# Propagation sweep: one gathered group per TensorE visit, with the visit, fold and feature schedule respaced

A Trainium2 kernel in raw Bass, reviewed for correctness before it was run.

## The reference

~~~python
import numpy as np
import jax
import jax.numpy as jnp
def _softmax(x, axis=-1):
    return jax.nn.softmax(x, axis=axis)
def _gelu(x):
    return jax.nn.gelu(x, approximate=True)
def _silu(x):
    return jax.nn.silu(x)
def _sigmoid(x):
    return jax.nn.sigmoid(x)
def _layernorm(x, axis=-1, eps=1e-05):
    m = jnp.mean(x, axis=axis, keepdims=True)
    v = jnp.var(x, axis=axis, keepdims=True)
    return (x - m) / jnp.sqrt(v + eps)
def _scatter_add(tgt, idx, src, axis=0):
    return tgt.at[idx].add(src)
def _segment_sum(src, seg, n):
    return jax.ops.segment_sum(src, seg, n)
kernel_name = 'mk_gnn_preln_d2_gnn_r8_b7bef5'
def setup_inputs(seed: int=0):
    np.random.seed(seed)
    _w = jnp.asarray
    def _rec_inputs():
        import jax
        import jax.numpy as jnp
        _gk = jax.random.key(seed)
        x = -0.0009044 + 1 * jax.random.normal(jax.random.fold_in(_gk, 1), (12500, 32), jnp.float32)
        src = jax.random.randint(jax.random.fold_in(_gk, 2), (200000,), 0, 12500, jnp.int32)
        dst = jax.random.randint(jax.random.fold_in(_gk, 3), (200000,), 0, 12500, jnp.int32)
        _o = jnp.argsort(dst, stable=True)
        src = src[_o]
        dst = dst[_o]
        edge_attr_16 = 0.000196303 + 1.00016 * jax.random.normal(jax.random.fold_in(_gk, 12), (200000, 16), jnp.float32)
        return (x, src, dst, edge_attr_16)
    x, src, dst, edge_attr_16 = _rec_inputs()
    def _L0_gnn_setup():
        import jax, jax.numpy as jnp
        import numpy as np
        N = 6250
        E = 200000
        DN = 32
        DE = 16
        DI = DN + DE
        DH = 2 * DI
        def _linear_params(key, fan_in, fan_out, dtype=jnp.float32):
            k1, k2 = jax.random.split(key)
            bound = 1.0 / np.sqrt(fan_in)
            w = jax.random.uniform(k1, (fan_in, fan_out), dtype, -bound, bound)
            b = jax.random.uniform(k2, (fan_out,), dtype, -bound, bound)
            return (w, b)
        key = jax.random.key(seed)
        ks = jax.random.split(key, 7)
        x = jax.random.normal(ks[0], (N, DN), dtype=jnp.float32)
        edge_index = jax.random.randint(ks[1], (2, E), 0, N, dtype=jnp.int64)
        edge_attr = jax.random.normal(ks[2], (E, DE), dtype=jnp.float32)
        w1a, b1a = _linear_params(ks[3], DI, DH)
        w1b, b1b = _linear_params(ks[4], DH, DH)
        w2a, b2a = _linear_params(ks[5], DN + DH, DI)
        w2b, b2b = _linear_params(ks[6], DI, DN)
        return {'x': x, 'edge_index': edge_index, 'edge_attr': edge_attr, 'w1a': w1a, 'b1a': b1a, 'w1b': w1b, 'b1b': b1b, 'w2a': w2a, 'b2a': b2a, 'w2b': w2b, 'b2b': b2b}
    _L0_gnn_all = _L0_gnn_setup()
    _L0_gnn_in = {k: v for k, v in _L0_gnn_all.items() if k in ('w1a', 'b1a', 'w1b', 'b1b', 'w2a', 'b2a', 'w2b', 'b2b')}
    del _L0_gnn_all
    def _L1_gnn_setup():
        import jax, jax.numpy as jnp
        import numpy as np
        N_NODES = 12500
        N_EDGES = 200000
        D_FEAT = 32
        K = 10
        ALPHA = 0.1
        key = jax.random.key(seed)
        k1, k2, k3 = jax.random.split(key, 3)
        feat = jax.random.normal(k1, (N_NODES, D_FEAT), dtype=jnp.float32)
        src = jax.random.randint(k2, (N_EDGES,), 0, N_NODES, dtype=jnp.int64)
        dst = jax.random.randint(k3, (N_EDGES,), 0, N_NODES, dtype=jnp.int64)
        return {'feat': feat, 'src': src, 'dst': dst}
    _L1_gnn_all = _L1_gnn_setup()
    _L1_gnn_in = {k: v for k, v in _L1_gnn_all.items() if k in ()}
    del _L1_gnn_all
    return {'x': x, 'src': src, 'dst': dst, 'edge_attr_16': edge_attr_16, 'L0_gnn_w1a': _L0_gnn_in['w1a'], 'L0_gnn_b1a': _L0_gnn_in['b1a'], 'L0_gnn_w1b': _L0_gnn_in['w1b'], 'L0_gnn_b1b': _L0_gnn_in['b1b'], 'L0_gnn_w2a': _L0_gnn_in['w2a'], 'L0_gnn_b2a': _L0_gnn_in['b2a'], 'L0_gnn_w2b': _L0_gnn_in['w2b'], 'L0_gnn_b2b': _L0_gnn_in['b2b']}
def reference(x, src, dst, edge_attr_16, L0_gnn_w1a, L0_gnn_b1a, L0_gnn_w1b, L0_gnn_b1b, L0_gnn_w2a, L0_gnn_b2a, L0_gnn_w2b, L0_gnn_b2b):
    import jax
    import jax.numpy as jnp
    def _L0_gnn_ref(x, edge_index, edge_attr, w1a, b1a, w1b, b1b, w2a, b2a, w2b, b2b):
        import jax, jax.numpy as jnp
        import numpy as np
        N = 6250
        E = 200000
        DN = 32
        DE = 16
        DI = DN + DE
        DH = 2 * DI
        def _linear_params(key, fan_in, fan_out, dtype=jnp.float32):
            k1, k2 = jax.random.split(key)
            bound = 1.0 / np.sqrt(fan_in)
            w = jax.random.uniform(k1, (fan_in, fan_out), dtype, -bound, bound)
            b = jax.random.uniform(k2, (fan_out,), dtype, -bound, bound)
            return (w, b)
        row = edge_index[0]
        col = edge_index[1]
        h = jnp.concatenate([x[row], edge_attr], axis=1)
        h = jnp.maximum(h @ w1a + b1a, 0.0)
        h = h @ w1b + b1b
        s = jax.ops.segment_sum(h, col, num_segments=x.shape[0])
        cnt = jax.ops.segment_sum(jnp.ones((col.shape[0],), x.dtype), col, num_segments=x.shape[0])
        agg = s / jnp.maximum(cnt, 1.0)[:, None]
        h2 = jnp.concatenate([x, agg], axis=1)
        h2 = jnp.maximum(h2 @ w2a + b2a, 0.0)
        return h2 @ w2b + b2b
    def _L1_gnn_ref(feat, src, dst):
        import jax, jax.numpy as jnp
        import numpy as np
        N_NODES = 12500
        N_EDGES = 200000
        D_FEAT = 32
        K = 10
        ALPHA = 0.1
        n = feat.shape[0]
        ones = jnp.ones(src.shape[0], dtype=feat.dtype)
        out_deg = jax.ops.segment_sum(ones, src, num_segments=n)
        in_deg = jax.ops.segment_sum(ones, dst, num_segments=n)
        src_norm = jnp.clip(out_deg, 1.0, None) ** (-0.5)
        dst_norm = jnp.clip(in_deg, 1.0, None) ** (-0.5)
        feat0 = feat
        def step(f, _):
            f = f * src_norm[:, None]
            agg = jax.ops.segment_sum(f[src], dst, num_segments=n)
            f = agg * dst_norm[:, None]
            f = (1.0 - ALPHA) * f + ALPHA * feat0
            return (f, None)
        feat, _ = jax.lax.scan(step, feat, None, length=K)
        return feat
    edge_index = jnp.stack([src, dst])
    h = jnp.maximum(_layernorm(x, axis=-1), 0.0)
    x = x + _L0_gnn_ref(h, edge_index, edge_attr_16, L0_gnn_w1a, L0_gnn_b1a, L0_gnn_w1b, L0_gnn_b1b, L0_gnn_w2a, L0_gnn_b2a, L0_gnn_w2b, L0_gnn_b2b)
    h = jnp.maximum(_layernorm(x, axis=-1), 0.0)
    x = x + _L1_gnn_ref(h, src, dst)
    return x
_drawn_inputs = setup_inputs
def setup_inputs(seed=0):
    import zlib
    import numpy as np
    out = dict(_drawn_inputs(seed))
    spreads = {}
    factors = {'edge_attr_16': 8.0,
     'L0_gnn_w1a': 4.525,
     'L0_gnn_b1a': 8.0,
     'L0_gnn_b1b': 3.651,
     'L0_gnn_b2a': 2.701}
    for name, (base, spread) in spreads.items():
        noise = np.random.default_rng([zlib.crc32(name.encode()), seed]).standard_normal(out[name].shape)
        drawn = base * np.exp(spread * noise) if base else spread * noise
        out[name] = jnp.asarray(drawn.astype(out[name].dtype))
    for name, factor in factors.items():
        out[name] = (out[name] * factor).astype(out[name].dtype)
    return out
~~~

## The kernel before

This version passed the check below.

Parts that the change does not touch are left out, as marked.

~~~python
from contextlib import ExitStack
import concourse.bass as bass
from concourse import mybir
FP32 = mybir.dt.float32
BF16 = mybir.dt.bfloat16
FP16 = mybir.dt.float16
FP8 = mybir.dt.float8e3
U8 = mybir.dt.uint8
I32 = mybir.dt.int32
U16 = mybir.dt.uint16
ALU = mybir.AluOpType
ACT = mybir.ActivationFunctionType
AX = mybir.AxisListType
P = 128
N = 12500
E = 200000
DN = 32
DE = 16
DI = DN + DE
DH = 2 * DI
STEPS = 10
ALPHA = 0.1
EPS = 1e-5
J = -(-N // P)
NP = P * J
NL = N - P * (J - 1)
G = 16
T = 1568
EP = P * T
EL = E - (P - 1) * T
PAD_NODE = NP - 1
BITS = 7
ROUND = 12582912.0
ZB = 7
ZJ = J // ZB
ZW = ZJ * DN
SLOTS = 2
SPLITS = 3
WF = SPLITS * DN
AHEAD_GROUPS = 7
BATCH = 2 * AHEAD_GROUPS
STARTED, HALFWAY = 3, 4
KC = 14
CHUNKS = J // KC
WD = 4
WBITS = 2
WINDOWS = NP // WD
WG = P // WD
PAIRS = WD // 2
WC = PAIRS * J
HIGH = 256.0
UPPER = 16.0
UNIT = 64.0
COUNT_LIMIT = 16
TD = T + SLOTS * G
# ... lines 56 to 62 left out
class Dram:
    def __init__(self, nc):
        dram = lambda name, shape, dt=FP32: nc.dram_tensor(name, shape, dt).ap()
# ... lines 66 to 72 left out
class Kept:
    def __init__(self, nc, ctx, dram, tag):
        self.tag, self.dram = tag, dram
        sb = lambda name, shape, dt=FP32: ctx.enter_context(nc.sbuf_tensor(f"{name}_{tag}", shape, dt))
        self.banks = ctx.enter_context(nc.psum_tensor(f"banks_{tag}", [P, 8, 512], FP32))
        self.attrs_copied = ctx.enter_context(nc.semaphore(f"attrs_copied_{tag}"))
# ... lines 79 to 98 left out
class Edges:
    def __init__(self, nc, ctx, tag):
        sb = lambda name, shape, dt=FP32: ctx.enter_context(nc.sbuf_tensor(f"{name}_{tag}", shape, dt))
# ... lines 102 to 107 left out
class Rows:
    def __init__(self, nc, ctx, tag):
        self.rows = ctx.enter_context(nc.sbuf_tensor(f"rows_{tag}", [P, AHEAD_GROUPS, G, 64], FP32))
        self.gathered = [ctx.enter_context(nc.semaphore(f"gathered{r}_{tag}")) for r in range(AHEAD_GROUPS)]
# ... lines 112 to 118 left out
class Loads:
    def __init__(self, nc, ctx, tag):
        sem = lambda name: ctx.enter_context(nc.semaphore(f"{name}_{tag}"))
        self.x_in, self.ends_in, self.weights_in = sem("x_in"), sem("ends_in"), sem("weights_in")
def setup(nc, b, edges, ins):
    with ExitStack() as ctx:
        sem = lambda name: ctx.enter_context(nc.semaphore(f"{name}_{b.tag}"))
        sb = lambda name, shape, dt=FP32: ctx.enter_context(nc.sbuf_tensor(f"{name}_{b.tag}", shape, dt))
# ... lines 127 to 131 left out
        LOADS, EVEN = 19, 112
# ... lines 133 to 187 left out
def begin_loads(nc, b, edges, ins, loads):
    with ExitStack() as ctx:
        sem = lambda name: ctx.enter_context(nc.semaphore(f"{name}_{b.tag}"))
        x_filled, ends_filled, filled, iotas, ident_made = sem("x_filled"), sem("ends_filled"), sem("filled"), sem("iotas"), sem("ident_made")
        iota_i = ctx.enter_context(nc.sbuf_tensor(f"iota_int_{b.tag}", [P, P], I32))
        block = ctx.enter_context(nc.Block())
        EVEN = 112
# ... lines 195 to 247 left out
def layer_norm_relu(nc, b, tag, x_in=None):
    tag = f"{tag}_{b.tag}"
    with ExitStack() as ctx:
        done = ctx.enter_context(nc.semaphore(f"ln_done_{tag}"))
        rooted = ctx.enter_context(nc.semaphore(f"ln_rooted_{tag}"))
        mean = ctx.enter_context(nc.sbuf_tensor(f"ln_mean_{tag}", [P, J], FP32))
        var = ctx.enter_context(nc.sbuf_tensor(f"ln_var_{tag}", [P, J], FP32))
        term = ctx.enter_context(nc.sbuf_tensor(f"ln_newton_{tag}", [P, J], FP32))
        square = ctx.enter_context(nc.sbuf_tensor(f"ln_square_{tag}", [P, J * DN], FP32))
# ... lines 257 to 284 left out
def store_table(nc, b, tile):
    with nc.semaphore(f"table_stored_{b.tag}") as stored, nc.Block() as block:
# ... lines 287 to 290 left out
def degrees(nc, b, edges, sides):
    with ExitStack() as ctx:
        sem = lambda name: ctx.enter_context(nc.semaphore(f"{name}_{b.tag}"))
        sb = lambda name, shape, dt=FP32: ctx.enter_context(nc.sbuf_tensor(f"{name}_{b.tag}", shape, dt))
# ... lines 295 to 352 left out
def sorted_degrees(nc, b, edges, ins, overfull, ahead, loads, spare):
    PIECES, ROUNDS, TOP = 4, 4, 8
    W, KEPT = T // PIECES, ROUNDS * TOP
    LIST, SPAN = PIECES * KEPT, 512
    assert T % PIECES == 0 and W < SPAN and NP * SPAN < 1 << 24 and LIST % G == 0
    with ExitStack() as ctx:
        sem = lambda name: ctx.enter_context(nc.semaphore(f"sorted_{name}_{b.tag}"))
        sb = lambda name, shape, dt=FP32: ctx.enter_context(nc.sbuf_tensor(f"sorted_{name}_{b.tag}", shape, dt))
# ... lines 361 to 484 left out
def edge_sums(nc, b, edges, agg_tile, messages, s, tiles, third=None):
    idx, rows, turn, msg, part_hot, spread, w_third = tiles
    sums, work = b.banks, b.banks[:, ZB, :]
    sums_to = per_node(agg_tile[:, :], DH + 1) if messages else per_node(b.f[:, :])
    with nc.Block() as block:
        @block.gpsimd
# ... lines 491 to 519 left out
        def _(dve):
# ... lines 521 to 523 left out
            if messages:
                nc.vector.tensor_copy(w_third[:, :], b.w1a[:, bass.ds(third * DN, DN)]).then_inc(s["ones"], 1)
            dve.wait_ge(s["ones"], 3 if messages else 2)
            with dve.Fori(0, T // G) as i:
                nc.vector.tensor_copy(idx[:, :], edges.src[:, bass.ds(i * G, G)]).then_inc(s["idx_ready"], 1)
# ... lines 529 to 545 left out
            for z in range(ZB):
                to = (sums_to[:, z * ZJ:(z + 1) * ZJ, bass.ds(third * DN, DN)] if messages
                      else sums_to[:, z * ZJ:(z + 1) * ZJ, :])
                nc.vector.tensor_copy(to, sums[:, z, 0:ZW].rearrange("p (j d) -> p j d", d=DN)).then_inc(s["copied"], 1)
            dve.wait_ge(s["copied"], ZB)
# ... lines 551 to 581 left out
def node_mlp(nc, b, agg_tile):
    B, L = 2, 7
    assert J % (B * L) == 0
    with ExitStack() as ctx:
        tag = b.tag
        sem = lambda name: ctx.enter_context(nc.semaphore(f"mlp_{name}_{tag}"))
# ... lines 588 to 590 left out
        sb = lambda name, shape: ctx.enter_context(nc.sbuf_tensor(f"{name}_{tag}", shape, FP32))
# ... lines 592 to 596 left out
        TURN, MIX, HIDDEN, OUT = 0, 2, 4, 6
# ... lines 598 to 685 left out
GATHER_SEMS = ("idx_ready", "taken", "rows_ready", "attrs", "attrs_ready", "turned", "turn_read", "ones", "mixed", "mix_read", "used", "hot",
               "summed", "copied", "scaled", "stored")
def general_layers(nc, b, edges, agg_tile):
    with ExitStack() as ctx:
        s = {name: ctx.enter_context(nc.semaphore(f"any_{name}")) for name in GATHER_SEMS}
        counters = [s[name] for name in GATHER_SEMS]
        s["gathered"] = ctx.enter_context(nc.semaphore("any_gathered"))
        sb = lambda name, shape, dt=FP32: ctx.enter_context(nc.sbuf_tensor(f"any_{name}", shape, dt))
# ... lines 694 to 740 left out
def store_result(nc, b, out, x):
    with nc.semaphore(f"result_added_{b.tag}") as added, nc.semaphore(f"result_stored_{b.tag}") as stored, nc.Block() as block:
# ... lines 743 to 751 left out
def prepare_sorted(nc, b, edges, ins, kept, ahead, spare):
    same, cont, last_row, window_row, unsorted, overfull = kept
    with ExitStack() as ctx:
        sem = lambda name: ctx.enter_context(nc.semaphore(f"{name}_{b.tag}"))
        sb = lambda name, shape, dt=FP32: ctx.enter_context(nc.sbuf_tensor(f"{name}_{b.tag}", shape, dt))
# ... lines 757 to 860 left out
def messages_and_counts(nc, b, edges, same, window_row, tail, out_int, ahead):
    Q = 4
    QC, QW = G // Q, WG // Q
    LW = SLOTS * WG
    with ExitStack() as ctx:
        sem = lambda name: ctx.enter_context(nc.semaphore(f"{name}_{b.tag}"))
        sb = lambda name, shape, dt=FP32: ctx.enter_context(nc.sbuf_tensor(f"{name}_{b.tag}", shape, dt))
# ... lines 868 to 897 left out
        T_BANK, S_BANK, M_BANK, C_BANK = 0, 1, 2, (4, 5, 6, 7)
        KEYS_AT = 384
        n_loops, PAIRS_A_LOOP = J // BATCH, BATCH // SLOTS
        KEYS_AHEAD, ATTRS_AHEAD = AHEAD_GROUPS - 1, AHEAD_GROUPS - SLOTS
        KEY_STEPS, RUN_STEPS = 6, G + 1
        READS = WG // 4
        FILLS = 12
# ... lines 905 to 939 left out
        def _(sp):
# ... lines 941 to 943 left out
            def store_counts(s, slot):
                at = slice(slot, slot + 1) if isinstance(slot, int) else bass.ds(slot, 1)
                sp.dma_start(b.dram.counts[:, :, at, :, :].rearrange("k p a j c -> p k (a j c)"),
                             stage[:, s, :, :].rearrange("p (k j) c -> p k (j c)", k=CHUNKS)).then_inc(counts_out[s], 16)
            def store_sums(s, at):
                sp.dma_start(b.dram.running[:, bass.ds(at * G, G) if not isinstance(at, int) else slice(at * G, (at + 1) * G), :],
                             sums[:, s, :, :]).then_inc(sums_out[s], 16)
            def load_attrs(g, r):
                sp.dma_start(rows[:, r, :, DN:DI], attrs[:, bass.ds(g * G, G) if not isinstance(g, int) else slice(g * G, (g + 1) * G), :]) \
                    .then_inc(attrs_in[r], 16)
            def step(i, t):
# ... lines 955 to 981 left out
        def _(dve):
# ... lines 983 to 997 left out
            def add_run(s, g, c):
                if c == 0:
                    dve.wait_ge(mix_read, g * Q + 1)
                before = sums[:, s, c - 1, :] if c else carry[:, :]
                at = bass.ds(g * G + c, 1) if not isinstance(g, int) else slice(g * G + c, g * G + c + 1)
                dve.wait_ge(summed, g * RUN_STEPS + (c + 1))
                nc.vector.scalar_tensor_tensor(out=sums[:, s, c, :], in0=before, scalar=same[:, at], in1=sums[:, s, c, :],
# ... lines 1005 to 1008 left out
            with dve.Fori(0, n_loops) as i:
                for t in range(BATCH):
                    g, k, s, r = i * BATCH + t, i * PAIRS_A_LOOP + t // SLOTS, t % SLOTS, t % AHEAD_GROUPS
                    r_keys = t // SLOTS
                    if s == 0:
# ... lines 1014 to 1025 left out
                        for half in range(2):
                            of_half = lambda t: t[:, :].rearrange("p (r h) -> p h r", h=2)[:, half, :]
                            unit = UPPER if half else 1.0
                            nc.vector.tensor_scalar(of_half(weight), of_half(odd), unit * (HIGH - 1.0), unit, ALU.mult,
                                                    ALU.add).then_inc(local_made, 1)
# ... lines 1031 to 1160 left out
def nodes_of_runs(nc, b, edges, agg_tile, cont, last_row, tail, out_int, counted_edges, crowded, parts):
    C, Q, QD = 7, P // DN, DI // 2
    GROUPS, BLOCKS_IN = J // C, DH // DN + 2
    H_AT, HAS_AT = DH // DN, DH // DN + 1
    N_COLS = C * DN
    NORM_TILES, NORM_STEPS = 2 * C, 14 + 2 * SPLITS - 1
    SKEW = 2
    with ExitStack() as ctx:
        sem = lambda name: ctx.enter_context(nc.semaphore(f"run_{name}_{b.tag}"))
        sb = lambda name, shape, dt=FP32: ctx.enter_context(nc.sbuf_tensor(f"run_{name}_{b.tag}", shape, dt))
# ... lines 1171 to 1197 left out
        HIDDEN, OUT, FOLDED = 0, 4, 7
        GATHER_LEAD = 4
        taken = sem("taken")
        IN_AT, OUT_AT, BIAS_AT = 0, BLOCKS_IN * DI, BLOCKS_IN * DI + 2 * DN
# ... lines 1202 to 1211 left out
        def _(dve):
# ... lines 1213 to 1221 left out
            for fb in range(BLOCKS_IN):
                at = 0 if fb == H_AT else (DH if fb == HAS_AT else fb * DN)
                nc.vector.tensor_copy(pick_in[:, fb, :, :], b.ident[:, at:at + DN].unsqueeze(1).broadcast_to([P, Q, DN])).then_inc(made, 1)
            dve.wait_ge(made, 7 + BLOCKS_IN)
# ... lines 1226 to 1322 left out
                        nc.vector.tensor_tensor(fs, fs, to, ALU.subtract).then_inc(normed, 1)
                dve.wait_ge(normed, before + NORM_STEPS)
            for g in range(GROUPS + SKEW):
                if g < GROUPS:
                    form(g)
                if g >= SKEW:
                    add(g - SKEW)
                    if (g - SKEW) % 2:
                        normalise((g - SKEW) // 2)
            dve.wait_ge(out_added, GROUPS)
        @block.scalar
        def _(act):
            act.wait_ge(w_turned, 1)
            nc.scalar.copy(w1b_t[:, :], ps[0:DH, FOLDED, 0:DH + 1]).then_inc(w_kept, 1)
            act.wait_ge(w_folded, 1)
            nc.scalar.copy(w_agg[:, :], ps[0:DH + 1, FOLDED, P:P + DI]).then_inc(folded_kept, 1)
            act.wait_ge(placed, 1)
            for q in range(Q):
                on = slice(q * DN, (q + 1) * DN)
                nc.scalar.copy(w_in[on, :, :, q * DN:q * DN + QD],
                               ps[on, FOLDED, IN_AT:OUT_AT].rearrange("p (f h d) -> p f h d", h=2, d=QD)).then_inc(placed_kept, 1)
                nc.scalar.copy(w_out[on, :, on], ps[on, FOLDED, OUT_AT:BIAS_AT].rearrange("p (h d) -> p h d", d=DN)).then_inc(placed_kept, 1)
            nc.scalar.copy(bias[:, :], ps[:, FOLDED, BIAS_AT:BIAS_AT + 2]).then_inc(placed_kept, 1)
            act.wait_ge(placed_kept, 2 * Q + 1)
            act.wait_ge(out_read, 13)
            nc.scalar.sqrt(b.src_norm[:, :], b.out_cap[:, :]).then_inc(out_rooted, 1)
            def rectify(g):
                if g >= 2:
                    act.wait_ge(out_made, g - 1)
                act.wait_ge(hidden, g + 1)
                for half in range(2):
                    nc.scalar.activation(mid[:, g % 2, half, :], ps[:, HIDDEN + 2 * (g % 2) + half, 0:N_COLS], ACT.Relu,
                                         bias=bias[:, half:half + 1]).then_inc(hidden_read, 1)
            for g in range(GROUPS + SKEW):
                if g >= SKEW and (g - SKEW) % 2:
                    k = (g - SKEW) // 2
                    act.wait_ge(normed, k * NORM_STEPS + 6)
                    nc.scalar.sqrt(mean[:, :], var[:, :]).then_inc(rooted, 1)
                if g < GROUPS:
                    rectify(g)
        @block.tensor
        def _(pe):
            nc.tensor.transpose(ps[0:DH, FOLDED, 0:DH + 1], b.w1b[:, :], b.ident[0:DH + 1, 0:DH + 1]).then_inc(w_turned, 1)
            pe.wait_ge(w_kept, 1)
            nc.tensor.matmul(ps[0:DH + 1, FOLDED, P:P + DI], w1b_t[:, :], b.w2a_agg[:, :], start=True, stop=True).then_inc(w_folded, 1)
            pe.wait_ge(folded_kept, 1)
            pe.wait_ge(made, 13 + BLOCKS_IN)
            for fb in range(BLOCKS_IN):
                rows, of = (DN, b.w2a_h[:, :]) if fb == H_AT else (DH + 1, w_agg[:, :])
                nc.tensor.matmul(ps[:, FOLDED, IN_AT + fb * DI:IN_AT + (fb + 1) * DI],
                                 pick_in[0:rows, fb, :, :].rearrange("p q d -> p (q d)"), of, start=True, stop=True)
            for half in range(2):
                pick = pick_mid[0:65, half, :, :].rearrange("p q d -> p (q d)")
                nc.tensor.matmul(ps[:, FOLDED, OUT_AT + half * DN:OUT_AT + (half + 1) * DN], pick, b.w2b[0:65, :], start=True, stop=True)
                last = nc.tensor.matmul(ps[:, FOLDED, BIAS_AT + half:BIAS_AT + half + 1], pick, bias_of[0:65, :], start=True, stop=True)
            last.then_inc(placed, 1)
            for third in range(DH // DN):
                pe.wait_ge(spread_made, third + 1)
                for z in range(ZB):
                    if third:
                        pe.wait_ge(carry_kept, (third - 1) * ZB + z + 1)
                    last = nc.tensor.matmul(ps[:, z, 0:ZW], end_hot[:, :], carry_rows[third % 2][:, z * ZW:(z + 1) * ZW], start=True, stop=True)
                last.then_inc(carried, 1)
            pe.wait_ge(carry_kept, (DH // DN) * ZB)
            pe.wait_ge(placed_kept, 2 * Q + 1)
            def hide(g):
                pe.wait_ge(turned, g + 1)
                for half in range(2):
                    for fb in range(BLOCKS_IN):
                        last = nc.tensor.matmul(ps[:, HIDDEN + 2 * (g % 2) + half, 0:N_COLS], w_in[:, fb, half, :],
                                                feats_t[:, g % 2, fb, :, :].rearrange("p t d -> p (t d)"),
                                                start=(fb == 0), stop=(fb == BLOCKS_IN - 1))
                last.then_inc(hidden, 1)
            def put_out(g):
                pe.wait_ge(hidden_read, 2 * (g + 1))
                if g >= 2:
                    pe.wait_ge(out_turned, g - 1)
                for half in range(2):
                    last = nc.tensor.matmul(ps[:, OUT + g % 2, 0:N_COLS], w_out[:, half, :], mid[:, g % 2, half, :],
                                            start=(half == 0), stop=(half == 1))
                last.then_inc(out_made, 1)
            for g in range(GROUPS + 1):
                if g < GROUPS:
                    hide(g)
                if g:
                    put_out(g - 1)
STRIPS = P // DN
TILES = 16
HEAD = J % TILES
BLOCKS = J // TILES - 1
UJ = 2
UNITS = KC // UJ
RING = 2
NIBBLES = 0x0F0F0F0F
FIRST_GATHERED = HEAD + BLOCKS * TILES
GATHERS = 256
GATHERED_EDGES = GATHERS * P
BANK_TILES = 4
GBANKS = TILES // BANK_TILES
GROUP = 4
GSLOTS = 8
PE_GROUPS = 2
PER_TARGET = E // N
assert HEAD == 2 and J % KC == 0 and KC % UJ == 0 and GATHERS % (GROUP * PE_GROUPS) == 0
assert J * DN * 4 <= GATHERS // 2 * P and 4 * GATHERS <= J * DN
def window_of(c):
    centre = (N - P * FIRST_GATHERED) - ((GATHERS - c) * P - P // 2) // PER_TARGET
    return min(max(centre - P // 2, 0), TILES * P - P)
def x_back(hots):
    return hots[:, 0:J * DN * 4 // P, :].rearrange("p c t -> p (c t)").bitcast(FP32)
def propagate(nc, b, ins, parts, hots, unsorted):
    with ExitStack() as ctx:
        sem = lambda name: ctx.enter_context(nc.semaphore(f"{name}_{b.tag}"))
        sb = lambda name, shape, dt=FP32: ctx.enter_context(nc.sbuf_tensor(f"{name}_{b.tag}", shape, dt))
        chunk_in = [sem(f"chunk_in{k}") for k in range(RING)]
        head_in, head_opened, prepared, opened, unit_used, stacked, passed = (
            sem("head_in"), sem("head_opened"), sem("prop_prepared"), sem("unit_opened"), sem("unit_used"), sem("stack_made"),
            sem("sweep_passed"))
        head_swept, head_drained, head_folded, head_read, head_fresh = (
            sem("head_swept"), sem("head_drained"), sem("head_folded"), sem("head_fold_read"), sem("head_parts_fresh"))
        drained, folded, folds_read, fresh, chain = (sem("block_drained"), sem("block_folded"),
                                                            sem("folds_read"), sem("parts_fresh"), sem("fresh_chain"))
        ends_in, x_kept, windows_made, ends_made, ends_turned, idx_made, hots_made, x_returned = (
            sem("last_ends_in"), sem("x_kept"), sem("windows_made"), sem("ends_made"), sem("ends_turned"), sem("gather_idx_made"),
            sem("hots_made"), sem("x_returned"))
        rows_in = [sem(f"feature_rows_in{k}") for k in range(GSLOTS)]
        table_stored = [sem(f"table_stored{k}") for k in range(2)]
        group_used, bank_drained, bank_folded, bank_read, bank_fresh = (
            sem("gather_group_used"), sem("gather_bank_drained"), sem("gather_bank_folded"), sem("gather_bank_read"),
            sem("gather_bank_fresh"))
        head = sb("head_counts", [P, CHUNKS, HEAD, KC, P], U8)
        packed = sb("packed_ring", [P, RING, TILES, KC, P // 2], U8)
        units = sb("count_units", [P, UNITS, TILES, UJ, P], U8)
        drain = sb("drained", [P, 2, (TILES // STRIPS) * P])
        head_drain = sb("head_drained_sums", [P, HEAD * P])
        stack, eye = sb("stacked_identities", [P, DN]), sb("unit_identity", [P, P])
        gain = sb("target_gain", [P, J])
        scaled, rest = sb("scaled", [P, TILES * DN]), sb("rest", [P, TILES * DN])
        row_cols, idx_at, drain_at = GSLOTS * GROUP * WF // 2, GSLOTS * GROUP * WF // 2, GSLOTS * GROUP * WF // 2 + GATHERS
        rows = b.x[:, 0:row_cols].bitcast(BF16).rearrange("p (s g w) -> p s g w", s=GSLOTS, g=GROUP)
        idx = b.x[:, idx_at:idx_at + GATHERS].bitcast(I32)
        bank_drain = b.x[:, drain_at:drain_at + 2 * BANK_TILES * P].rearrange("p (k c) -> p k c", k=2)
        scratch = lambda at, cols: b.f[:, at * GATHERS:at * GATHERS + cols]
        src_i, dst_i = scratch(0, GATHERS).bitcast(I32), scratch(1, GATHERS).bitcast(I32)
        low_i, high_i = scratch(2, GATHERS).bitcast(I32), scratch(3, GATHERS).bitcast(I32)
        part_f, place_f, row_f, dst_f, local_f = (scratch(at, GATHERS) for at in range(4, 9))
        local16 = scratch(9, GATHERS // 2).bitcast(BF16)
        first_i, first_f, off = scratch(10, 2).bitcast(I32), b.f[:, 10 * GATHERS + 2:10 * GATHERS + 4], b.f[:, 10 * GATHERS + 4:10 * GATHERS + 8]
        block = ctx.enter_context(nc.Block())
        SWEEP, FOLD, HEAD_SWEEP, HEAD_FOLD, GATHER_BANK = (0, 1), (2, 3), 4, 5, (6, 7)
        BANK_FOLD_AT = P
        COLS = (TILES // STRIPS) * P
        BANK_COLS = BANK_TILES * P
        steps2 = STEPS // 2
        CHAIN = 2 + 2 * SPLITS
        FEATS = BLOCKS + 1 + GBANKS
        STORES = FEATS
        BLOCK_UNITS = CHUNKS * UNITS
        STEP_CHUNKS, STEP_UNITS = BLOCKS * CHUNKS, BLOCKS * BLOCK_UNITS
        STEP_GROUPS = GATHERS // GROUP
        AHEAD = 2
        HEAD_AFTER = 2
        TERMS = J * SPLITS
        LEAD = UNITS + 1
        FOLD_BEHIND = 6
        assert STEP_CHUNKS * 2 % RING == 0
        last_of_bank = [max(c for c in range(GATHERS) if window_of(c) < (k + 1) * BANK_COLS) for k in range(GBANKS)]
        first_of_bank = [min(c for c in range(GATHERS) if window_of(c) + P > k * BANK_COLS) for k in range(GBANKS)]
        per_visit = GROUP * PE_GROUPS
        visit_unit = lambda visit: (230 + 73 * visit - (54 if visit >= 18 else 0)) // 10
        bank_visit = [last_of_bank[k] // per_visit for k in range(GBANKS)]
        fold_unit = [visit_unit(v) + FOLD_BEHIND for v in bank_visit[:-1]]
        feature_unit = [u + LEAD for u in fold_unit]
        BANKS_BEFORE_HEAD = sum(u < (HEAD_AFTER + 2) * BLOCK_UNITS + AHEAD for u in fold_unit)
        assert BANKS_BEFORE_HEAD == 2
        half_of = lambda side, m: (side * BLOCKS + m) % 2
        @block.sync
        def _(sp):
            def load(slot, k, m):
                at = SLOTS + HEAD + m * TILES
                sp.dma_start(packed[:, slot, :, :, :].rearrange("p a j c -> p (a j c)"),
                             b.dram.counts[k, :, at:at + TILES, :, :].rearrange("p a j c -> p (a j c)")).then_inc(chunk_in[slot], 16)
            first_units = units[:, 0:4, :, :, :].rearrange("p u a j c -> p (u a j c)")
            sp.dma_start(first_units[:, 0:CHUNKS * HEAD * KC * P // 2].rearrange("p (k c) -> p k c", k=CHUNKS),
                         b.dram.counts[:, :, SLOTS:SLOTS + HEAD, :, :].rearrange("k p a j c -> p k (a j c)")).then_inc(head_in, 16)
            with sp.Fori(0, steps2) as tt:
                for g in range(2 * STEP_CHUNKS):
                    m, k = divmod(g % STEP_CHUNKS, CHUNKS)
                    sp.wait_ge(opened, tt * (2 * STEP_UNITS) + (g + 1) * UNITS)
                    sp.sem_inc(passed, 1)
                    load(g % RING, k, m)
            for c in range(RING):
                sp.wait_ge(opened, STEPS * STEP_UNITS + (c + 1) * UNITS)
                load(c, c, 0)
            sp.wait_ge(group_used, GSLOTS + (STEPS - 1) * STEP_GROUPS + (J * DN * 4 // P) // GROUP + 1)
            sp.dma_start(x_back(hots), b.dram.x_saved).then_inc(x_returned, 16)
            for slot in range(RING):
                sp.wait_ge(chunk_in[slot], (STEPS * STEP_CHUNKS // RING + 1) * 16)
            sp.wait_ge(x_returned, 16)
            sp.wait_ge(table_stored[0], 16 + STEPS // 2 * STORES * 16)
            sp.wait_ge(table_stored[1], STEPS // 2 * STORES * 16)
        @block.gpsimd
        def _(pool):
            nc.gpsimd.iota(first_i[:, :], pattern=[[P * P // PER_TARGET, 2]], base=N - P * FIRST_GATHERED - P // 2 - (GATHERS * P - P // 2) // PER_TARGET,
                           channel_multiplier=P // PER_TARGET).then_inc(windows_made, 1)
            nc.gpsimd.memset(stack[:, :], 0.0).then_inc(stacked, 1)
            for k in range(STRIPS):
                pool.wait_ge(stacked, k + 1)
                nc.gpsimd.affine_select(out=stack[:, :], in_=stack[:, :], compare_op=ALU.not_equal, fill=UNIT,
                                        base=-k * DN, pattern=[[-1, DN]], channel_multiplier=1).then_inc(stacked, 1)
            pool.wait_ge(idx_made, 1)
            with pool.Fori(0, steps2) as tt:
                for side in range(2):
                    t = tt * 2 + side
                    pool.wait_ge(table_stored[side], tt * (STORES * 16) + (STORES * 16 if side else 16))
                    pool.sem_inc(passed, 1)
                    for g in range(STEP_GROUPS):
                        pool.wait_ge(group_used, t * STEP_GROUPS + (g + 1))
                        pool.sem_inc(passed, 1)
                        for i in range(GROUP):
                            c = g * GROUP + i
                            pool.indirect_dma_start(out=rows[:, g % GSLOTS, i, :], out_offset=None, in_=b.dram.feature_rows[side],
                                                    in_offset=bass.IndirectOffsetOnAxis(ap=idx[:, c:c + 1], axis=0)).then_inc(rows_in[g % GSLOTS], 16)
        @block.scalar
        def _(act):
            def keep_rows(side, where):
                act.dma_start(b.dram.feature_rows[side].rearrange("(p j) w -> p j w", j=J)[:, where, :].rearrange("p j w -> p (j w)"),
                              parts[:, side, where, :].rearrange("p j w -> p (j w)")).then_inc(table_stored[side], 16)
            def drain_block(t, side, m):
                n = t * BLOCKS + m
                act.wait_ge(unit_used, n * BLOCK_UNITS + (BLOCK_UNITS + UNITS))
                act.wait_ge(folded, n + 1)
                nc.scalar.copy(drain[:, half_of(side, m), :], b.banks[:, SWEEP[half_of(side, m)], 0:COLS]).then_inc(drained, 1)
            def drain_head(t):
                act.wait_ge(head_swept, t + 1)
                act.wait_ge(head_folded, t + 1)
                nc.scalar.copy(head_drain[:, :], b.banks[:, HEAD_SWEEP, 0:HEAD * P]).then_inc(head_drained, 1)
            def drain_bank(t, k):
                act.wait_ge(group_used, t * STEP_GROUPS + (GSLOTS + (bank_visit[k] + 1) * PE_GROUPS))
                act.wait_ge(bank_folded, t * GBANKS + (k + 1))
                nc.scalar.copy(bank_drain[0:WF, k % 2, :], b.banks[0:WF, GATHER_BANK[k % 2], 0:BANK_COLS]).then_inc(bank_drained, 1)
            def keep_block(t, side, m):
                act.wait_ge(fresh, t * BLOCKS + (m + BLOCKS + 1))
                act.sem_inc(passed, 1)
                keep_rows(1 - side, slice(HEAD + m * TILES, HEAD + (m + 1) * TILES))
            def keep_head(t, side):
                act.wait_ge(head_fresh, t + 2)
                act.sem_inc(passed, 1)
                keep_rows(1 - side, slice(0, HEAD))
            def keep_bank(t, side, k):
                act.wait_ge(bank_fresh, t * GBANKS + (k + GBANKS + 1))
                act.sem_inc(passed, 1)
                at = FIRST_GATHERED + k * BANK_TILES
                keep_rows(1 - side, slice(at, at + BANK_TILES))
            for ends, to in ((ins["src"], src_i), (ins["dst"], dst_i)):
                act.dma_start(to.rearrange("p (h e) -> p h e", h=2), ends[E - GATHERED_EDGES:E].rearrange("(h c e) -> c h e", h=2, e=P)).then_inc(ends_in, 16)
            act.dma_start(b.dram.x_saved, b.x[:, :]).then_inc(x_kept, 16)
            keep_rows(0, slice(0, J))
            act.sem_inc(drained, 2)
            act.sem_inc(head_drained, 1)
            act.sem_inc(bank_drained, 2)
            with act.Fori(0, steps2) as tt:
                for side in range(2):
                    t = tt * 2 + side
                    drain_block(t, side, 0)
                    keep_block(t, side, 0)
                    drain_bank(t, 0)
                    drain_block(t, side, 1)
                    keep_bank(t, side, 0)
                    keep_block(t, side, 1)
                    drain_block(t, side, 2)
# ... lines 1594 to 1607 left out
        def _(dve):
# ... lines 1609 to 1654 left out
            def new_features(q, side, got, taken, done, where):
# ... lines 1656 to 1668 left out
                for k in range(SPLITS):
                    part = parts[:, 1 - side, where, k * DN:(k + 1) * DN]
                    of, left = (t1, t2) if k % 2 == 0 else (t2, t1)
                    step(nc.vector.tensor_copy(part, of))
                    if k < SPLITS - 1:
# ... lines 1674 to 1690 left out
            PIECE = 32
# ... lines 1692 to 1707 left out
            with dve.Fori(0, steps2) as tt:
                for side in range(2):
                    t = tt * 2 + side
                    q = t * FEATS
                    for m in range(BLOCKS):
                        for v in range(m * BLOCK_UNITS + early, (m + 1) * BLOCK_UNITS + early):
                            if v < STEP_UNITS:
                                open_unit(tt, side, v)
                            elif side == 0:
                                open_unit(tt, 1, v - STEP_UNITS)
                            else:
                                open_unit(tt + 1, 0, v - STEP_UNITS)
                            if v in feature_unit:
# ... lines 1721 to 1731 left out
        def _(pe):
# ... lines 1733 to 1749 left out
            def fold_bank(t, k):
# ... lines 1751 to 1759 left out
                last.then_inc(bank_folded, 1)
            def gathered_sums(t, visit):
                for g in range(visit * PE_GROUPS, (visit + 1) * PE_GROUPS):
                    pe.wait_ge(rows_in[g % GSLOTS], t * (STEP_GROUPS // GSLOTS * GROUP * 16) + (g // GSLOTS + 1) * (GROUP * 16))
                    pe.sem_inc(passed, 1)
# ... lines 1765 to 1817 left out
            def sweep_and_gather(t, m, side, first, last_unit):
                for v in range(first, last_unit):
                    sweep_units(t, m, side, v, v + 1)
                    at = m * BLOCK_UNITS + v
                    for visit in range(GATHERS // per_visit):
                        if visit_unit(visit) == at:
                            gathered_sums(t, visit)
                    if at in fold_unit:
                        fold_bank(t, fold_unit.index(at))
# ... lines 1827 to 1842 left out
            with nc.Fori(0, steps2, engines=[pe.engine], hint_back_edge=True) as tt:
                for side in range(2):
                    t = tt * 2 + side
                    for m in range(BLOCKS):
                        sweep_and_gather(t, m, side, AHEAD, BLOCK_UNITS)
                        if m < BLOCKS - 1:
                            sweep_and_gather(t, m + 1, side, 0, AHEAD)
                        else:
                            sweep_units(t + 1, 0, 1 - side, 0, AHEAD)
                            fold_bank(t, GBANKS - 1)
# ... lines 1853 to 1860 left out
def needs_general(nc, b, counted_edges, crowded, unsorted, flag):
    with nc.semaphore("flag_made") as made, nc.semaphore("flag_turned") as turned, \
            nc.sbuf_tensor("bad_rows", [P, 4], FP32) as bad, nc.Block() as block:
# ... lines 1864 to 1883 left out
def general_way(nc, ins, out, dram):
    with ExitStack() as ctx:
        b = Kept(nc, ctx, dram, "any")
        edges = Edges(nc, ctx, "any")
        agg_tile = ctx.enter_context(nc.sbuf_tensor("agg_nodes_any", [P, J * (DH + 1)], FP32))
# ... lines 1889 to 1892 left out
def fast_way(nc, ins, out, dram, flag):
    with ExitStack() as ctx:
        b = Kept(nc, ctx, dram, "fast")
        counted_edges = ctx.enter_context(nc.sbuf_tensor("counted_edges", [P, 1], FP32))
        crowded = ctx.enter_context(nc.sbuf_tensor("most_edges", [P, 1], FP32))
        unsorted = ctx.enter_context(nc.sbuf_tensor("unsorted", [P, 1], FP32))
        overfull = ctx.enter_context(nc.sbuf_tensor("overfull", [P, 1], FP32))
        parts = ctx.enter_context(nc.sbuf_tensor("feature_parts_fast", [P, 2, J, WF], BF16))
        spare = parts[:, :, :, :].rearrange("p s j w -> p (s j w)").bitcast(FP32)
        with ExitStack() as edge_ctx:
            sb = lambda name, shape: edge_ctx.enter_context(nc.sbuf_tensor(name, shape, FP32))
            edges = Edges(nc, edge_ctx, "fast")
            same, cont, last_row, tail = sb("same_target", [P, G + T]), sb("run_goes_on", [P, 1]), sb("last_row", [P, J]), sb("last_sums", [P, DH])
            window_row = edge_ctx.enter_context(nc.sbuf_tensor("window_row", [SLOTS * WG, J // SLOTS + AHEAD_GROUPS], I32))
            out_int = edge_ctx.enter_context(nc.sbuf_tensor("out_int_fast", [P, 2, WC], I32))
# ... lines 1908 to 1916 left out
        hots = ctx.enter_context(nc.sbuf_tensor("gathered_hots", [P, GATHERS, P], U8))
# ... lines 1918 to 1920 left out
def program(nc, ins, out):
    dram = Dram(nc)
    with nc.sbuf_tensor("general_flag", [1, 1], I32) as flag:
# ... lines 1924 to 1928 left out
INPUTS = ["x", "src", "dst", "edge_attr_16", "L0_gnn_w1a", "L0_gnn_b1a", "L0_gnn_w1b", "L0_gnn_b1b",
          "L0_gnn_w2a", "L0_gnn_b2a", "L0_gnn_w2b", "L0_gnn_b2b"]
def kernel(**inputs):
# ... lines 1932 to 1936 left out
    for name in INPUTS:
        a = np.ascontiguousarray(inputs[name])
        arrays[f"in_{name}"] = a
        ins[name] = nc.dram_tensor(f"in_{name}", a.shape, mybir.dt.from_np(a.dtype), kind="ExternalInput").ap()
    out = nc.dram_tensor("out_nodes", (N, DN), FP32, kind="ExternalOutput").ap()
# ... lines 1942 to 1945 left out
~~~

## The change

The propagate stage interleaves its gathered-edge matmuls with the dense count sweep. The change halves each visit to one group of four gathers and doubles the visits to 64, so that TensorE takes gathered rows in smaller, more even pieces and row slots free up sooner. The visit formula is rescaled to about 3.65 units per visit, keeping the 5.4-unit pull-back for the second half that allows for the head sweep. Fold and feature positions follow from the formula.

~~~diff
--- before.py
+++ after.py
@@ -1420,9 +1420,9 @@
 BANK_TILES = 4
 GBANKS = TILES // BANK_TILES
 GROUP = 4
 GSLOTS = 8
-PE_GROUPS = 2
+PE_GROUPS = 1
 PER_TARGET = E // N
 assert HEAD == 2 and J % KC == 0 and KC % UJ == 0 and GATHERS % (GROUP * PE_GROUPS) == 0
 assert J * DN * 4 <= GATHERS // 2 * P and 4 * GATHERS <= J * DN
 def window_of(c):
@@ -1488,9 +1488,9 @@
         assert STEP_CHUNKS * 2 % RING == 0
         last_of_bank = [max(c for c in range(GATHERS) if window_of(c) < (k + 1) * BANK_COLS) for k in range(GBANKS)]
         first_of_bank = [min(c for c in range(GATHERS) if window_of(c) + P > k * BANK_COLS) for k in range(GBANKS)]
         per_visit = GROUP * PE_GROUPS
-        visit_unit = lambda visit: (230 + 73 * visit - (54 if visit >= 18 else 0)) // 10
+        visit_unit = lambda visit: (200 + 36 * visit + visit // 2 - (54 if visit >= 36 else 0)) // 10
         bank_visit = [last_of_bank[k] // per_visit for k in range(GBANKS)]
         fold_unit = [visit_unit(v) + FOLD_BEHIND for v in bank_visit[:-1]]
         feature_unit = [u + LEAD for u in fold_unit]
         BANKS_BEFORE_HEAD = sum(u < (HEAD_AFTER + 2) * BLOCK_UNITS + AHEAD for u in fold_unit)
~~~

## The check

The check is the build for the chip, then a run in the instruction-level simulator with its race detector on. The run must end, and the outputs must be finite and agree with the reference within bounds. The ways it can end:

A. it passes
B. a data race: two accesses to the same memory (SBUF, PSUM or DRAM) that nothing orders, a PSUM bank conflict among them
C. a semaphore race: a wait that different increments can meet, or an increment or clear that is not ordered with a wait and can change what the wait sees
D. deadlock or hang: instructions wait on each other for ever, whether the build finds the cycle, the simulator stops, or the run times out
E. NaN or inf turns up in an output or on the way
F. wrong values: finite, but they differ from the reference by more than the check allows
G. a read of memory that was never written or still holds another tile's data, or an access out of bounds
H. the build refuses the kernel: no space, an operand or instruction that the hardware rules do not allow, or a check of the builder such as low-precision accumulation
I. the chip stops the program with an error

## The review, before the run

**Constants.** J=98, HEAD=2, BLOCKS=5, BLOCK_UNITS=49, STEP_UNITS=245, STEP_GROUPS=64, GSLOTS=8. `window_of(c)` reduces to clamp(8c−104, 0, 1920). That gives `last_of_bank` = 76, 140, 204, 255 and `first_of_bank` = 0, 62, 126, 190.

**Derived schedule.** `per_visit` is 4, so visit equals group and `bank_visit` = 19, 35, 51, 63. `fold_unit` becomes 95, 153, 206 (was 94, 153, 206). `feature_unit` becomes 103, 161, 214. `BANKS_BEFORE_HEAD` is still 2, so the assert holds. The first visit falls at unit 20 and the last at (200+2268+31−54)//10 = 244, which is the last unit of a step. Every visit is issued exactly once.

**Order of visits (least trusted).** The pull-back of 54 now exceeds one visit's spacing of about 36.5; before, the spacing was 73.
- Visit 34: 1441//10 = 144.
- Visit 35: (200+1260+17)//10 = 147.
- Visit 36: (200+1296+18−54)//10 = 146.
- Visit 37: 1496//10 = 149.

The old formula gave 147 and 149 around its step, so it was monotonic. `sweep_and_gather` issues a visit where `visit_unit(visit) == at`. Unit 146 is m=2, v=48, and unit 147 is m=3, v=0, which comes next. TensorE therefore consumes group 36 before group 35 in every step.

**Row slots.** The pool frees slots by count alone: `pool.wait_ge(group_used, t * STEP_GROUPS + (g + 1))`. The waits on this semaphore show an initial offset of 8. Group 43 goes to slot 3, as does group 35 (35 % 8 = 3). Its wait is for 64t+44, meaning 36 groups used in this step. That count is reached by groups 0..34 plus 36. The gathers of group 43 may then write `rows[:, 3, ...]` while TensorE has yet to read group 35 there. Nothing else orders group 43's writes into the slot and TensorE's read of group 35.

**PSUM drain.** `drain_bank(t, 1)` waits for `group_used` ≥ 64t+8+36, the same early count. Column c=140, in group 35, has its window at 1016..1143, so it still owes eight columns to gather bank 1. ScalarE may copy `GATHER_BANK[1]` before or during that matmul. `bank_folded` only protects the `bank_drain` half. This is a second unordered pair, and the Trainium skill's PSUM page treats such a read against a TensorE write as a collision.

**Semaphore side effect.** TensorE's wait for group 35 is `rows_in[3]` ≥ 320 plus the step base. Group 43's increments to the same semaphore can now arrive before that wait. A semaphore report is therefore a possible first symptom. The overlapping writes begin before group 43's completion increments, so the memory report is likelier to come first.

**Checked and found safe.**
- Other visits: spacing of three or four units, no two on one unit, ascending apart from the swap.
- Bank starts: groups 0, 15, 31 and 47 stay in order, and reuse of a PSUM bank still follows the drain of bank k−2.
- Bank 0, 2 and 3 drain counts: 28, 60 and 72 cover exactly the needed groups.
- `x_back(hots)`: waits for 25 groups of the last step (columns 0..99) and needs 98; order is intact there.
- Hang: group 36's gather needs only 29 uses, and total increments per step stay at 64, so no wait starves.
- Feature of bank 0 moves one unit, to 103; unless the hidden `early` equals 5 it stays in the same block loop.
- Shapes, dtypes and SBUF sizes are unchanged.

If no detector fired, group 35's one-hots could be multiplied with group 43's rows, and the values would be wrong.

Chances: A 3%, B 67%, C 17%, D 3%, E 1%, F 7%, G 1%, H 0.5%, I 0.5%.

Forecast: B.

## The result

The version failed with a data race.

~~~text
RaceCondition: Single-core race (core 0)
READ(x_nodes_fast) without proper synchronization with prior op WRITE(x_nodes_fast) that updates feature_rows_in3_fast to 336, but this READ only waited on feature_rows_in3_fast >= 320. The prior op is SDMA packets on SWDGE queue 0 (qPoolDynamic) engines 0,1,2,3,4,5,6,7,8,9,10,11,12,13,14,15 (#1889 on engine 0).
Prior Instruction I-13065 :  PL DMACopy out=[dt.bfloat16@x_nodes_fast_set+1152:[[6272, 128], [1, 96]]] in=[dt.bfloat16@feature_rows0_set:[[96, 12544], [1, 96]], dt.int32@x_nodes_fast_set+1708:[[3136, 128], [1, 1]], R[Pool_last_index_13063]] queue=qPoolDynamic mode=Copy oob_is_err=True cce_op=AluOpType.bypass single_packet=False ant_dge_precooked=False  update:S[feature_rows_in3_fast]+=16
Current Instruction I-22743 :  PE Matmult out=[dt.float32@banks_fast_set+4088:[[4096, 96], [1, 8]]] in=[dt.float8e3@gathered_hots_set+17920:[[32768, 128], [1, 8]], dt.bfloat16@x_nodes_fast_set+1152:[[6272, 128], [1, 96]]] start_tensor_calc=False stop_tensor_calc=False tile_size=(128, 128) tile_position=(0, 0) 
~~~

## The repair

A later version passed the same check. Against the failing version:

~~~diff
--- before.py
+++ after.py
@@ -1483,19 +1483,19 @@
         AHEAD = 2
         HEAD_AFTER = 2
         TERMS = J * SPLITS
         LEAD = UNITS + 1
         FOLD_BEHIND = 6
         assert STEP_CHUNKS * 2 % RING == 0
         last_of_bank = [max(c for c in range(GATHERS) if window_of(c) < (k + 1) * BANK_COLS) for k in range(GBANKS)]
         first_of_bank = [min(c for c in range(GATHERS) if window_of(c) + P > k * BANK_COLS) for k in range(GBANKS)]
         per_visit = GROUP * PE_GROUPS
-        visit_unit = lambda visit: (200 + 36 * visit + visit // 2 - (54 if visit >= 36 else 0)) // 10
+        visit_unit = lambda visit: (200 + 36 * visit + visit // 2) // 10 if visit < 36 else max((146 + 36 * visit + visit // 2) // 10, 149)
         bank_visit = [last_of_bank[k] // per_visit for k in range(GBANKS)]
         fold_unit = [visit_unit(v) + FOLD_BEHIND for v in bank_visit[:-1]]
         feature_unit = [u + LEAD for u in fold_unit]
         BANKS_BEFORE_HEAD = sum(u < (HEAD_AFTER + 2) * BLOCK_UNITS + AHEAD for u in fold_unit)
         assert BANKS_BEFORE_HEAD == 2
         half_of = lambda side, m: (side * BLOCKS + m) % 2
         @block.sync
         def _(sp):
             def load(slot, k, m):
~~~

## Why

**The fault.** This line pulls later visits back by 54 tenths of a unit:

`visit_unit = lambda visit: (200 + 36 * visit + visit // 2 - (54 if visit >= 36 else 0)) // 10`

With `PE_GROUPS = 1` neighbouring visits are only about 36.5 tenths apart, so the pull-back makes the schedule step backwards:

- Visit 35: (200+1260+17)//10 = 147.
- Visit 36: (200+1296+18−54)//10 = 146.

`sweep_and_gather` issues a visit at the unit where `visit_unit(visit) == at`, so TensorE uses group 36 before group 35. The earlier formula had spacing 73 and gave 147 and 149 around its pull-back, so it never reversed.

**From there to the message.** The gather queue frees slots by count: `pool.wait_ge(group_used, t * STEP_GROUPS + (g + 1))`. For g = 43 in step 0 it needs 44. With the starting credit of 8 that the other waits imply, that is 36 used groups. Groups 0..34 and group 36 make 36. Group 43 shares slot 3 with group 35, which is still unread.

These numbers in the message fit this:

- Each gather adds 16 to its slot's semaphore, so a group adds 64. In slot 3, group 35 is the fifth group, and its wait is (35//8+1)·64 = 320.
- 336 is the first gather of the sixth group, 43. Its index column is at 1708 = 1536 + 172, and 172 = 43·4.
- Its destination, 1152 = 3·4·96, is slot 3, entry 0.
- The matmul reads hots at 17920 = 140·128, the first column of group 35. It writes at 4088 = 7·512 + 504, which is the last eight columns of PSUM bank 7.

**The repair.** For visits from 36 on, the formula becomes `max((146 + 36 * visit + visit // 2) // 10, 149)`. Here 146 is just 200 − 54, so the split form alone changes nothing. The `max` moves visit 36 from 146 to 149. Visit 37 was already at 149. Two visits now share that unit, and `for visit in range(GATHERS // per_visit)` issues 36 before 37.

The order is ascending again, so a count of 36 means groups 0..35. That is a cure, not silence. `fold_unit` stays 95, 153, 206, and `PE_GROUPS = 1` stays too, so single-group visits were not the fault in themselves.

The same early count also met the `group_used` wait of `drain_bank(t, 1)` before group 35's eight columns were added to bank 7. The repair removes that as well.

**Not settled.** The run stopped at the row slot, so no run shows the PSUM pair being reported or the outputs going wrong. The ScalarE lines around `drain_bank(t, 1)` are left out, so another wait there may hold that copy back. The lines that increment `group_used` are left out; one increment per group is inferred from the waits.

## On a chip

It can do harm on a chip: nothing makes group 43's gather wait for the matmul that reads group 35 from the same bytes, so that matmul can read the wrong rows, though whether it does depends on timing (not run). If ScalarE reaches the drain of bank 7 that early, it could also miss eight columns or collide with the matmul, which the Trainium skill's PSUM page says raises an error and can return wrong data. The missing order at the row slot rests on the code and the tool message.

## The review in hindsight

The review forecast B and named the very pair the tool reported. The deciding step was to evaluate the formula on both sides of its jump, "Visit 35: (200+1260+17)//10 = 147" against "(200+1296+18−54)//10 = 146", instead of accepting the average spacing. It then carried the swap into the counting semaphore: "That count is reached by groups 0..34 plus 36." With 43 and 35 both in slot 3, the race followed.

It also gave the wait value of 320 and the eight columns of c=140, both of which appear in the message. It put the memory report ahead of a semaphore report, and that held. The PSUM pair it listed second comes from the same swap but was not reported by this run; with ScalarE lines left out, that nothing else orders it is not certain.

## What to carry to other kernels

When a schedule comes from a formula with a jump in it, compare the jump with the spacing each time the spacing changes, and evaluate the entries on both sides. A counting semaphore says how many uses are over, not which ones; a ring freed by such a count with no slack, as here, relies on its consumer going in the producer's order. One swap can break any wait on that count, so look at each of them, here the slot reuse, the bank drain and the wait ahead of `x_back(hots)`.
